# A change to a kernel

A Trainium2 kernel in raw Bass. Each change is traced through the code before it is run; then its result is given, and at the end why.

## The inputs

The reference program's inputs, by name, type and shape:

~~~text
x: float32 [4, 256, 256]
ctx_1024: float32 [4, 256, 128]
L0_xattn_in_proj_w: float32 [256, 128]
L0_xattn_conv_w: float32 [256, 4]
L0_xattn_conv_b: float32 [256]
L0_xattn_x_proj_w: float32 [40, 256]
L0_xattn_dt_proj_w: float32 [256, 8]
L0_xattn_dt_proj_b: float32 [256]
L0_xattn_A_log: float32 [256, 16]
L0_xattn_D: float32 [256]
L0_ffn_w_gate: float32 [1024, 256]
L0_ffn_w_up: float32 [1024, 256]
L0_ffn_w_down: float32 [256, 1024]
L1_xattn_in_proj_w: float32 [256, 128]
L1_xattn_conv_w: float32 [256, 1, 4]
L1_xattn_conv_b: float32 [256]
L1_xattn_x_proj_w: float32 [40, 256]
L1_xattn_dt_proj_w: float32 [256, 8]
L1_xattn_dt_proj_b: float32 [256]
L1_xattn_A_log: float32 [256, 16]
L1_xattn_D: float32 [256]
L1_ffn_gate_w: float32 [256, 8]
L1_ffn_w1: float32 [8, 256, 176]
L1_ffn_w3: float32 [8, 256, 176]
L1_ffn_w2: float32 [8, 176, 256]
~~~

## The kernel

This version passes the check below. Parts that the changes do not touch are left out, as marked.

~~~python
import numpy as np
import concourse.bass as bass
from concourse import mybir
from contextlib import ExitStack
P = 128
B, L, DX = 4, 256, 256
TOK = B * L
CH = 512
NB = CH // L
NCH = TOK // CH
TT = CH // P
DM, DI, DS, DR, DC = 128, 256, 16, 8, 4
HV = DI // P
EB = P // DS
# ... lines 15 to 20 left out
NE, EI = 8, 176
MOE = NE * EI
EPS = 1e-5
NPART = 3
PADW = DC - 1 + L
LEAD = 4
NDA, NHB = 5, 9
SUMLAG = 7
def tiles_of(p):
    return HID // P if p < NCH else MOE // P
def first_tile(p):
    return sum(tiles_of(i) for i in range(p))
def schedule():
    at = {}
    def put(slot, *step):
# ... lines 36 to 87 stand in the diff
def bank_uses():
    uses = []
# ... lines 90 to 107 stand in the diff
USE = bank_uses()
def build(nc, x, ctx_t, in_proj_t, channel, x_proj_t, dt_proj_t, a_log, w_gate_t, w_up_t, w_down_t,
          route_w, w1_t, w3_t, w2_t, sel_spread, sel_sum, perm, ident, sel_weight, small, out):
    f32, bf16, u32 = mybir.dt.float32, mybir.dt.bfloat16, mybir.dt.uint32
    ALU, ACT = mybir.AluOpType, mybir.ActivationFunctionType
    ctx = ExitStack()
    with ctx:
        def sb(name, shape, dt=f32):
            return ctx.enter_context(nc.sbuf_tensor(name, shape, dt))
        def sem(name):
            return ctx.enter_context(nc.semaphore(name))
        xs = sb("xs", [P, TOK // P, DX])
        ctxt = sb("ctxt", [P, TOK])
        inp = sb("inp", [P, 2, HV, P])
        chan = sb("chan", [P, 2, HV, 7])
        xpr = sb("xpr", [P, 2, HV, DR + 2 * DS])
# ... lines 124 to 129 left out
        hid = sb("hid", [P, MOE // P, CH])
# ... lines 131 to 135 left out
        sml = sb("sml", [P, NE + TT])
        sels = sb("sels", [NPART * 32, 4, P], bf16)
        selw = sb("selw", [NPART * NE, MOE], bf16)
        aneg = sb("aneg", [P, 2, BP])
        xbc = sb("xbc", [P, 2, HV, 2, EB, DS])
        dperm = sb("dperm", [P, 2, HV, P])
        xpad = sb("xpad", [P, HV, NB, PADW])
        conv = sb("conv", [P, HV, NB, L])
        u = sb("u", [P, 2, HV, CH])
        brep = sb("brep", [P, 2, CH])
# ... lines 146 to 155 stand in the diff
        hst = sb("hst", [P, NHB, CH])
        sz = sb("sz", [P, HV, CH])
        bns = [sb(f"bns{i}", [P, TT, 6]) for i in range(2)]
        mv = [sb(f"mv{i}", [P, TT, 2]) for i in range(2)]
        ve = [sb(f"ve{i}", [P, TT]) for i in range(2)]
        rstd = [sb(f"rstd{i}", [P, TT]) for i in range(2)]
        shift = sb("shift", [P, TT])
        xn = sb("xn", [P, TT, DX])
        xnt = sb("xnt", [P, KX, CH])
        th = sb("th", [P, 2, CH])
        lg = sb("lg", [P, TT, NE])
        top = sb("top", [P, TT, NE])
        tix = sb("tix", [P, TT, NE], u32)
# ... lines 169 to 177 left out
        whb = sb("whb", [P, TT, NPART, NE], bf16)
        wr = sb("wr", [P, TT, 2, NE])
        wprt = sb("wprt", [P, TT, NPART, NE])
        wts = sb("wts", [NPART * NE, CH], bf16)
        def bank(name):
            return ctx.enter_context(nc.psum_tensor(name, [P, CH], f32))
# ... lines 184 to 186 left out
        gen = [bank(f"gen{i}") for i in range(3)]
        in_ctx, in_sel, in_x, in_ffn, in_moe, in_w = (sem(n) for n in (
            "in_ctx", "in_sel", "in_x", "in_ffn", "in_moe", "in_w"))
        consts_made, a_exp, a_made = sem("consts_made"), sem("a_exp"), sem("a_made")
# ... lines 191 to 207 stand in the diff
        block = ctx.enter_context(nc.Block())
        NIN = {"ctx": 5, "sel": 4, "x": 1, "ffn": 3, "moe": 4}
        def full(eng, use):
            b, n = USE[use]
            eng.wait_ge(bank_full[b], n + 1)
            return gen[b]
        def free(ins, use):
            ins.then_inc(bank_read[USE[use][0]], 1)
# ... lines 216 to 228 stand in the diff
            for k in range(NPART):
                for s in range(4):
                    sync.dma_start(stack[32 * k:32 * k + 32, h, :, s, :],
                                   parts[32 * s:32 * s + 32, k, :, h, :]).then_inc(stacked[h], 16)
        @block.sync
        def _(sync):
            sync.dma_start(ctxt[:], ctx_t).then_inc(in_ctx, 16)
            sync.dma_start(inp[:], in_proj_t).then_inc(in_ctx, 16)
            sync.dma_start(chan[:], channel).then_inc(in_ctx, 16)
            sync.dma_start(xpr[:], x_proj_t).then_inc(in_ctx, 16)
# ... lines 239 to 243 left out
            sync.dma_start(xs[:], x).then_inc(in_x, 16)
            sync.dma_start(idn[:], ident).then_inc(in_moe, 16)
            sync.dma_start(sml[:], small).then_inc(in_moe, 16)
            sync.dma_start(selw32, sel_weight).then_inc(in_moe, 16)
            sync.dma_start(rw[:], route_w).then_inc(in_moe, 16)
# ... lines 249 to 260 left out
            for c in range(NCH):
                for i in range(2):
                    p = NCH + c
                    wait_read(sync, ("down", p, i))
                    t = TT * c + 2 * i
                    sync.dma_start(out[:, t:t + 2, :], xs[:, t:t + 2, :]).then_inc(stored, 16)
            sync.wait_ge(stored, 16 * 2 * NCH)
        @block.tensor
        def _(pe):
            def claim(use):
                b, n = USE[use]
                if n >= 1:
                    pe.wait_ge(bank_read[b], n)
                return gen[b]
            def done(ins, use):
                ins.then_inc(bank_full[USE[use][0]], 1)
            def project(p):
                lay, c = divmod(p, NCH)
                if p == 0:
                    pe.wait_ge(in_ctx, 16 * NIN["ctx"])
                for h in range(HV):
# ... lines 282 to 300 stand in the diff
                for h in range(HV):
                    ps = claim(("project_dt", p, h))
                    done(nc.tensor.matmul(ps[:], dtp[:, lay, h, :], dtlo[:], start=True, stop=True),
                         ("project_dt", p, h))
            def spread(k, quantity, banks, ready):
# ... lines 306 to 308 left out
                if i == 0:
                    pe.wait_ge(stacked[h], 16 * 4 * NPART * (p + 1))
                nc.tensor.matmul(banks[k % 2][:], sels[:, j, :], stack[:, h, quantity, s, :],
                                 start=True, stop=True).then_inc(ready, 1)
# ... lines 313 to 320 left out
            def sum_batch(m):
# ... lines 322 to 324 left out
                if s == 0:
                    if half >= 1:
                        pe.wait_ge(y_gated, half)
                    if m == 0:
                        pe.wait_ge(consts_made, 2)
# ... lines 330 to 332 left out
                for j in range(4):
                    last = nc.tensor.matmul(yps[32 * j:32 * j + 32, :], sely[:, s, :], hst[:, (4 * m + j) % NHB, :],
                                            start=False, stop=(s == 3), skip_group_check=True)
                last.then_inc(y_summed, 1)
            def turn_y(p):
                if p == 0:
                    pe.wait_ge(in_moe, 16 * NIN["moe"])
                pe.wait_ge(y_gated, 2 * (p + 1))
                for i in range(2):
                    ps = claim(("turn_y", p, i))
                    for t in range(2):
                        for h in range(HV):
                            last = nc.tensor.transpose(ps[:, t * DX + h * P:t * DX + (h + 1) * P],
                                                       sz[:, h, (2 * i + t) * P:(2 * i + t + 1) * P], idn[:])
                    done(last, ("turn_y", p, i))
            def turn_x(p):
                pe.wait_ge(ffn_normed, p + 1)
                for k in range(KX):
                    ps = claim(("turn_x", p, k))
                    for t in range(TT):
                        last = nc.tensor.transpose(ps[:, t * P:(t + 1) * P], xn[:, t, k * P:(k + 1) * P], idn[:])
                    done(last, ("turn_x", p, k))
            def route(p):
                for k in range(KX):
                    wait_read(pe, ("turn_x", p, k))
                ps = claim(("route", p))
                for t in range(TT):
                    for k in range(KX):
                        last = nc.tensor.matmul(ps[:, t * NE:(t + 1) * NE], xnt[:, k, t * P:(t + 1) * P],
                                                rw[:, k, :], start=(k == 0), stop=(k == KX - 1))
                done(last, ("route", p))
            def turn_w(p):
                pe.wait_ge(weights_made, p - NCH + 1)
                ps = claim(("turn_w", p))
                for t in range(TT):
                    last = nc.tensor.transpose(ps[0:NPART * NE, t * P:(t + 1) * P],
                                               wprt[:, t].rearrange("p k e -> p (k e)"), idn[:])
                done(last, ("turn_w", p))
            def gate_or_up(p, t, which):
                if which == "gate" and t == 0:
                    for k in range(KX):
                        wait_read(pe, ("turn_x", p, k))
                    if p == 0:
                        pe.wait_ge(in_ffn, 16 * NIN["ffn"])
# ... lines 377 to 379 left out
                ps = claim((which, p, t))
                for k in range(KX):
                    last = nc.tensor.matmul(ps[:], w[:, k, t * P:(t + 1) * P], xnt[:, k, :],
                                            start=(k == 0), stop=(k == KX - 1))
                done(last, (which, p, t))
            def weight(p, t):
                if t == 0:
                    wait_read(pe, ("turn_w", p))
                ps = claim(("weight", p, t))
                done(nc.tensor.matmul(ps[:], selw[:, t * P:(t + 1) * P], wts[:], start=True, stop=True),
                     ("weight", p, t))
            def down(p, t):
                n = tiles_of(p)
# ... lines 393 to 399 stand in the diff
                    last = nc.tensor.matmul(ps[:, o * DX:(o + 1) * DX], hid[:, k, t * P:(t + 1) * P],
                                            wc[:, k, :], start=(k == 0), stop=(k == n - 1))
                if o == 1:
                    done(last, ("down", p, i))
            for slot in SLOTS:
# ... lines 405 to 408 left out
                m, r = divmod(slot - SUMLAG, 4)
                if r == 0 and 0 <= m < NBLK // 4:
                    sum_batch(m)
                for kind, p, *at in AT.get(slot, []):
# ... lines 413 to 419 stand in the diff
                        turn_y(p)
                    elif kind == "turn_x":
                        turn_x(p)
                    elif kind == "route":
                        route(p)
                    elif kind == "turn_w":
                        turn_w(p)
                    elif kind == "gate":
# ... lines 428 to 435 stand in the diff
        def _(act):
            steps = [0]
            def then(ins):
                steps[0] += 1
                ins.then_inc(act_step, 1)
                act.wait_ge(act_step, steps[0])
            def pad(p):
                if p == 0:
                    act.wait_ge(zeroed, 1)
# ... lines 445 to 451 stand in the diff
            def conv_silu(p):
                lay = p // NCH
# ... lines 454 to 495 stand in the diff
                    act.wait_ge(a_made, 1)
                    act.wait_ge(zeroed, 2)
                if k >= NDA:
                    act.wait_ge(scanned, k - NDA + 1)
                act.wait_ge(delta_spread, k + 1)
                nc.scalar.activation(da[:, k % NDA, :, 1:], dps[k % 2][:].rearrange("p (b l) -> p b l", b=NB)[:, :, 1:],
                                     ACT.Exp, scale=aneg[:, p // NCH, b:b + 1]).then_inc(decayed, 1)
            def gate_silu(p):
                act.wait_ge(gate_shift, p + 1)
                if p >= 1:
                    full(act, ("turn_y", p - 1, 1))
                for t in range(TT):
                    b, h = divmod(t, HV)
                    nc.scalar.activation(sz[:, h, b * L:(b + 1) * L], xs[:, TT * (p % NCH) + t, :], ACT.Silu,
                                         bias=shift[:, t:t + 1], scale=rstd[0][:, t:t + 1]).then_inc(gate_ready, 1)
            def keep_xt(p):
                for k in range(KX):
                    ps = full(act, ("turn_x", p, k))
                    ins = nc.scalar.activation(xnt[:, k, :], ps[:], ACT.Copy)
                    free(ins, ("turn_x", p, k))
            def tanh(p, t):
# ... lines 517 to 523 stand in the diff
            for slot in SLOTS:
                if 0 <= slot + LEAD < NBLK:
                    decay(slot + LEAD)
                for kind, p, *at in AT.get(slot, []):
                    if kind == "pad":
                        pad(p)
# ... lines 530 to 542 stand in the diff
                        keep_xt(p)
                    elif kind == "tanh":
                        tanh(p, at[0])
                    elif kind == "route_exp":
                        act.wait_ge(routed, p - NCH + 1)
                        nc.scalar.activation(e21[:], d21[:], ACT.Exp).then_inc(route_expd, 1)
                    elif kind == "keep_w":
                        ps = full(act, ("turn_w", p))
                        ins = nc.scalar.activation(wts[:], ps[0:NPART * NE, :], ACT.Copy)
                        free(ins, ("turn_w", p))
        @block.vector
        def _(dve):
            steps = [0]
            def then(ins):
# ... lines 557 to 596 stand in the diff
                if k % BP == 0:
                    wait_read(dve, ("project_bc", p, 0))
                nc.vector.tensor_tensor(ups[k % 2][:], ups[k % 2][:], brep[:, p % 2, :], ALU.mult)\
                    .then_inc(weighted, 1)
            def scan(k):
# ... lines 602 to 605 left out
                nc.vector.tensor_tensor_scan(hst[:, k % NHB, :], da[:, k % NDA].rearrange("p b l -> p (b l)"),
                                             ups[k % 2][:], 0.0, ALU.mult, ALU.add).then_inc(scanned, 1)
            def gate_y(half):
                p, h = divmod(half, HV)
# ... lines 610 to 629 stand in the diff
                                               op0=ALU.mult, op1=ALU.mult).then_inc(gate_shift, 1)
            def add_y(p):
                c = p % NCH
                for i in range(2):
                    ps = full(dve, ("turn_y", p, i))
                    t = TT * c + 2 * i
                    rows = xs[:, t:t + 2, :].rearrange("p a b -> p (a b)")
# ... lines 637 to 670 stand in the diff
                rows = xs[:, t:t + 2, :].rearrange("p a b -> p (a b)")
                ins = nc.vector.tensor_tensor(rows, ps[:], rows, ALU.add)
                free(ins, ("down", p, i))
            def top2(p):
                ps = full(dve, ("route", p))
                ins = nc.vector.tensor_copy(lg[:].rearrange("p t e -> p (t e)"), ps[:, 0:TT * NE])
# ... lines 677 to 684 stand in the diff
                dve.wait_ge(route_expd, p - NCH + 1)
                then(nc.vector.tensor_scalar(s21[:], e21[:], 1.0, None, ALU.add))
                then(nc.vector.reciprocal(p1[:], s21[:]))
                then(nc.vector.tensor_tensor(p2[:], e21[:], p1[:], ALU.mult))
                for t in range(TT):
                    nc.vector.tensor_scalar(m1[:, t, :], sml[:, 0:NE], tif[:, t, 0:1], p1[:, t:t + 1],
                                            ALU.is_equal, ALU.mult)
                    ins = nc.vector.tensor_scalar(m2[:, t, :], sml[:, 0:NE], tif[:, t, 1:2], p2[:, t:t + 1],
                                                  ALU.is_equal, ALU.mult)
                then(ins)
                then(nc.vector.tensor_tensor(wtok[:], m1[:], m2[:], ALU.add))
                left = wtok[:]
                for k in range(NPART):
# ... lines 698 to 702 left out
            nc.vector.memset(xpad[:, :, :, 0:DC - 1], 0.0).then_inc(zeroed, 1)
# ... lines 704 to 711 left out
            ins.then_inc(consts_made, 1)
            dve.wait_ge(in_sel, 16 * NIN["sel"])
            nc.vector.tensor_copy(sels[:], sels32)
            for lay in range(2):
                for h in range(HV):
                    ins = nc.vector.tensor_scalar(dperm[:, lay, h, :], prm[:], chan[:, lay, h, 6:7], None, ALU.mult)
            ins.then_inc(consts_made, 1)
            dve.wait_ge(a_exp, 1)
            nc.vector.tensor_scalar(aneg[:], aneg[:], -1.0, None, ALU.mult).then_inc(a_made, 1)
            for slot in SLOTS:
# ... lines 722 to 726 left out
                if r == 0 and 0 <= half < NBLK // BH:
                    gate_y(half)
                if slot == 0:
# ... lines 730 to 745 stand in the diff
                        add_y(p)
                    elif kind == "ffn_norm":
                        ffn_norm(p)
                    elif kind == "top2":
# ... lines 750 to 757 stand in the diff
        def _(pool):
            def times_c(k):
                p = k // BP
                pool.wait_ge(scanned, k + 1)
                if k % BP == 0:
# ... lines 763 to 781 stand in the diff
    a = {k: np.ascontiguousarray(v) for k, v in inputs.items()}
    f = np.float32
    q = np.arange(P)
    chan_of_q = 32 * (q // 8 % 4) + 8 * (q // 32) + q % 8
    order = np.concatenate([h * P + chan_of_q for h in range(HV)])
    layers = ("L0_xattn_", "L1_xattn_")
    def stacked(name, lay_out):
        return np.stack([lay_out(a[n + name]) for n in layers])
    def rows(w):
        return w[order].reshape(HV, P, -1).transpose(1, 0, 2)
# ... lines 792 to 808 left out
        "route_w": k_tiles(a["L1_ffn_gate_w"]),
# ... lines 810 to 827 left out
~~~

## The check

Each version is built for the chip and then run in the instruction-level simulator with its race detector on. The run must end, and the outputs must be finite and agree with the reference within bounds. A version can fail by a data race, a semaphore race, a deadlock, NaN or inf, wrong values, a read of memory that it has not written, or a refusal by the build. The simulator fills memory that was never written with NaN and refuses most reads of bytes that still belong to an earlier tile. The race detector takes semaphore waits and drains, with what follows from them, as order. Queue order serves between TensorE's matmuls and transposes, except in the row-tile case below; on another engine it does not order a compute instruction's write after an earlier compute instruction's read, whatever the distance. It also counts as data races, when nothing orders them, two engines on one PSUM bank and 32-partition quadrant, reads included; two matmuls from different row tiles of one tiling mode into one bank and quadrant; and two Pool instructions in which different Q7 cores both read or both write the same 16 partitions, the cores being counted from each operand's start partition. A wait on an engine's compute instruction covers its earlier compute instructions. Most reads of SBUF or PSUM bytes last written under another tensor's name are refused, padding included.

## Change 1, to the kernel above

~~~diff
--- before.py
+++ after.py
@@ -36,52 +36,72 @@
         at.setdefault(slot, []).append(step)
     for p in range(NPASS):
         s = BP * (p - 1)
-        put(s + 0, "project", p)
-        put(s + 1, "pad", p)
-        put(s + 2, "conv", p, 0)
-        put(s + 3, "conv", p, 1)
-        put(s + 5, "conv_silu", p)
-        put(s + 6, "project_bc", p)
-        put(s + 7, "keep_bc", p)
-        put(s + 8, "project_dt", p)
-        put(s + 9, "dt_exp", p)
-        put(s + 10, "delta", p)
-        for q in range(2):
-            put(s + 11 + q, "hi", p, q)
-            put(s + 12 + q, "rest", p, q)
-            put(s + 13 + q, "mid", p, q)
-            put(s + 14 + q, "lo", p, q)
+        put(s - 12, "project", p)
+        put(s - 10, "pad", p)
+        for k in range(DC):
+            put(s - 8 + k, "tap", p, k)
+        put(s - 3, "conv_silu", p)
+        for i in range(3):
+            put(s - 1 + i, "project_bc", p, i)
+            put(s + 1 + i, "keep_bc", p, i)
+        put(s + 4, "project_dt", p)
+        put(s + 6, "dt_bias", p)
+        put(s + 7, "dt_abs", p)
+        put(s + 8, "dt_exp", p)
+        put(s + 9, "dt_ln", p)
+        put(s + 11, "round_up", p)
+        for h, k in ((0, s + 12), (1, s + 14)):
+            put(k, "lost", p, h)
+            put(k + 1 + h, "log_sum", p, h)
+            put(k + 2 + 2 * h, "delta", p, h)
+            put(k + 4 + 2 * h, "delta_u", p, h)
+        for (q, h), k in zip(((0, 0), (1, 0), (0, 1), (1, 1)), (s + 15, s + 17, s + 19, s + 21)):
+            put(k, "hi", p, q, h)
+            put(k + 2, "rest", p, q, h)
+            put(k + 3, "mid", p, q, h)
+            put(k + 5, "lo", p, q, h)
         s = BP * p
-        put(s + 3, "gate_stats", p)
-        put(s + 4, "gate_rstd", p)
-        put(s + 5, "gate_shift", p)
-        put(s + 6, "gate_silu", p)
+        put(s + 10, "gate_stats", p)
+        put(s + 11, "gate_aggr", p)
+        put(s + 12, "gate_rstd", p)
+        put(s + 14, "gate_shift", p)
+        put(s + 15, "gate_silu", p)
         s = BP * (p + 1)
-        put(s + 4, "turn_y", p)
-        put(s + 5, "add_y", p)
-        put(s + 6, "ffn_rstd", p)
-        put(s + 7, "ffn_norm", p)
-        put(s + 9, "turn_x", p)
-        put(s + 10, "keep_xt", p)
         moe = p >= NCH
-        if moe:
-            put(s + 11, "route", p)
-            put(s + 12, "top2", p)
-            put(s + 13, "route_exp", p)
-            put(s + 14, "route_w", p)
-            put(s + 15, "turn_w", p)
-            put(s + 16, "keep_w", p)
+        put(s + 7, "turn_y", p)
+        put(s + 8, "add_y", p)
+        put(s + 9, "ffn_stats", p)
+        put(s + 10, "ffn_aggr", p)
+        put(s + 11, "ffn_rstd", p)
+        put(s + 13, "ffn_norm", p)
+        put(s + 14, "turn_x", p)
+        put(s + 15, "keep_xt", p)
         n = tiles_of(p)
         for i in range(2 * n):
-            k = s + (16 + (i * 3) // 4 if moe else 11 + i)
+            k = s + 17 + i
             put(k, "gate" if i % 2 == 0 else "up", p, i // 2)
-            put(k + 1, "tanh" if i % 2 == 0 else "hidden", p, i // 2)
-        k = s + (32 if moe else 28)
+            if i % 2 == 0:
+                put(k + 1, "tanh", p, i // 2)
+                put(k + 1, "silu", p, i // 2)
+            else:
+                put(k + 1, "hidden", p, i // 2)
+        k = s + 17 + 2 * n + 1
+        if moe:
+            put(s + 17, "route", p)
+            put(s + 18, "top2", p)
+            put(s + 20, "route_exp", p)
+            put(s + 22, "route_w", p)
+            put(s + 24, "turn_w", p)
+            put(s + 25, "keep_w", p)
+            for t in range(n):
+                j = s + max(27 + t, 20 + 2 * t)
+                put(j, "weight", p, t)
+                put(j + 1, "weigh", p, t)
+            k = s + 20 + 2 * n
         for t in range(TT):
-            put(k + t, "down", p, t)
-        put(k + TT // 2, "add_down", p, 0)
-        put(k + TT, "add_down", p, 1)
-        put(k + TT, "store", p)
+            put(k + t + t // 2, "down", p, t)
+        put(k + 2, "add_down", p, 0)
+        put(k + 5, "add_down", p, 1)
     return at
 AT = schedule()
 SLOTS = range(min(AT), max(AT) + 1)
@@ -90,18 +110,10 @@
     for slot in SLOTS:
         for step in AT.get(slot, []):
             kind, p = step[0], step[1]
-            if kind in ("project", "project_dt"):
-                uses += [(kind, p, h) for h in range(HV)]
-            elif kind == "project_bc":
-                uses += [(kind, p, i) for i in range(3)]
-            elif kind in ("turn_y", "turn_x"):
-                uses += [(kind, p, h) for h in range(2)]
-            elif kind in ("route", "turn_w", "gate"):
+            if kind in ("project", "project_dt", "turn_y", "turn_x"):
+                uses += [(kind, p, i) for i in range(2)]
+            elif kind in ("project_bc", "route", "turn_w", "gate", "up", "weight"):
                 uses.append(step)
-            elif kind == "up":
-                uses.append(step)
-                if p >= NCH:
-                    uses.append(("weight",) + step[1:])
             elif kind == "down" and step[2] % 2 == 0:
                 uses.append(("down", p, step[2] // 2))
     return {u: (n % 3, n // 3) for n, u in enumerate(uses)}
@@ -146,10 +158,10 @@
         crep = sb("crep", [P, 2, CH])
         dtlo = sb("dtlo", [DR, CH])
         dtv = conv[:].rearrange("p h b l -> p (h b l)")
-        dta = sb("dta", [P, HV * CH])
         dtt = sb("dtt", [P, HV * CH])
         dtl = sb("dtl", [P, HV * CH])
-        val = sb("val", [P, 2, HV * CH])
+        dta = sb("dta", [P, HV * CH])
+        val = sb("val", [P, 2, HV, CH])
         parts = sb("parts", [P, NPART, 2, HV, CH], bf16)
         stack = sb("stack", [NPART * 32, HV, 2, 4, CH], bf16)
         da = sb("da", [P, NDA, NB, L])
@@ -191,17 +203,20 @@
         zeroed = sem("zeroed")
         bank_full = [sem(f"bank_full{i}") for i in range(3)]
         bank_read = [sem(f"bank_read{i}") for i in range(3)]
-        convolved, u_ready = sem("convolved"), sem("u_ready")
-        dt_ready, val_ready = sem("dt_ready"), sem("val_ready")
+        tapped, u_ready = sem("tapped"), sem("u_ready")
+        abs_ready, exp_ready, ln_ready, rounded, lost_ready, log_summed = (sem(n) for n in (
+            "abs_ready", "exp_ready", "ln_ready", "rounded", "lost_ready", "log_summed"))
+        delta_ready, delta_u_ready = sem("delta_ready"), sem("delta_u_ready")
         hi_ready, rest_ready, mid_ready, lo_ready = (sem(n) for n in (
             "hi_ready", "rest_ready", "mid_ready", "lo_ready"))
         stacked = [sem(f"stacked{h}") for h in range(HV)]
         delta_spread, decayed, u_spread, weighted, scanned, c_weighted, y_summed, y_gated = (sem(n) for n in (
             "delta_spread", "decayed", "u_spread", "weighted", "scanned", "c_weighted", "y_summed", "y_gated"))
-        gate_var, gate_rstd, gate_shift, gate_ready = (sem(n) for n in (
-            "gate_var", "gate_rstd", "gate_shift", "gate_ready"))
-        ffn_var, ffn_rstd, ffn_normed, tanh_ready = (sem(n) for n in (
-            "ffn_var", "ffn_rstd", "ffn_normed", "tanh_ready"))
+        stats_made, aggregated, var_ready, rstd_ready = (
+            [sem(f"{n}_{norm}") for norm in ("gate", "ffn")]
+            for n in ("stats_made", "aggregated", "var_ready", "rstd_ready"))
+        gate_shift, gate_ready, ffn_normed, tanh_ready = (sem(n) for n in (
+            "gate_shift", "gate_ready", "ffn_normed", "tanh_ready"))
         routed, route_expd, weights_made = (sem(n) for n in ("routed", "route_expd", "weights_made"))
         stored = sem("stored")
         act_step, dve_step, pool_step = sem("act_step"), sem("dve_step"), sem("pool_step")
@@ -216,13 +231,15 @@
         def wait_read(eng, use):
             b, n = USE[use]
             eng.wait_ge(bank_read[b], n + 1)
-        def wait_hidden(eng, n):
+        def tile_use(kind, n):
             p = max(i for i in range(NPASS) if first_tile(i) <= n)
-            wait_read(eng, ("up" if p < NCH else "weight", p, n - first_tile(p)))
+            return kind, p, n - first_tile(p)
+        def order(p, q, h):
+            return 4 * p + 2 * h + q + 1
         def stack_parts(sync, p, h):
-            sync.wait_ge(hi_ready, 2 * (p + 1))
-            sync.wait_ge(mid_ready, 2 * (p + 1))
-            sync.wait_ge(lo_ready, 2 * (p + 1))
+            sync.wait_ge(hi_ready, order(p, 1, h))
+            sync.wait_ge(mid_ready, order(p, 1, h))
+            sync.wait_ge(lo_ready, order(p, 1, h))
             if p >= 1:
                 sync.wait_ge(delta_spread, BP * (p - 1) + BH * (h + 1))
                 sync.wait_ge(u_spread, BP * (p - 1) + BH * (h + 1))
@@ -282,19 +299,18 @@
                     ps = claim(("project", p, h))
                     done(nc.tensor.matmul(ps[:], inp[:, lay, h, :], ctxt[:, c * CH:(c + 1) * CH],
                                           start=True, stop=True), ("project", p, h))
-            def project_bc(p):
+            def project_bc(p, i):
                 lay = p // NCH
-                pe.wait_ge(u_ready, 2 * (p + 1))
-                if p == 0:
-                    pe.wait_ge(consts_made, 1)
-                for i in range(3):
-                    ps = claim(("project_bc", p, i))
-                    for h in range(HV):
-                        lhs = (xbc[:, lay, h, i].rearrange("p c n -> p (c n)") if i < 2
-                               else xpr[:, lay, h, 0:DR])
-                        o = ps[:] if i < 2 else ps[0:DR, :]
-                        last = nc.tensor.matmul(o, lhs, u[:, p % 2, h, :], start=(h == 0), stop=(h == HV - 1))
-                    done(last, ("project_bc", p, i))
+                if i == 0:
+                    pe.wait_ge(u_ready, 2 * (p + 1))
+                    if p == 0:
+                        pe.wait_ge(consts_made, 1)
+                ps = claim(("project_bc", p, i))
+                for h in range(HV):
+                    lhs = xbc[:, lay, h, i].rearrange("p c n -> p (c n)") if i < 2 else xpr[:, lay, h, 0:DR]
+                    o = ps[:] if i < 2 else ps[0:DR, :]
+                    last = nc.tensor.matmul(o, lhs, u[:, p % 2, h, :], start=(h == 0), stop=(h == HV - 1))
+                done(last, ("project_bc", p, i))
             def project_dt(p):
                 lay = p // NCH
                 wait_read(pe, ("project_bc", p, 2))
@@ -393,7 +409,7 @@
                 i, o = divmod(t, 2)
                 if o == 0:
                     ps = claim(("down", p, i))
-                    wait_hidden(pe, first_tile(p) + n - 1)
+                    wait_read(pe, ("up" if p < NCH else "weight", p, n - 1))
                 else:
                     ps = gen[USE[("down", p, i)][0]]
                 for k in range(n):
@@ -413,7 +429,7 @@
                     if kind == "project":
                         project(p)
                     elif kind == "project_bc":
-                        project_bc(p)
+                        project_bc(p, at[0])
                     elif kind == "project_dt":
                         project_dt(p)
                     elif kind == "turn_y":
@@ -428,8 +444,8 @@
                         gate_or_up(p, at[0], "gate")
                     elif kind == "up":
                         gate_or_up(p, at[0], "up")
-                        if p >= NCH:
-                            weight(p, at[0])
+                    elif kind == "weight":
+                        weight(p, at[0])
                     elif kind == "down":
                         down(p, at[0])
         @block.scalar
@@ -445,7 +461,7 @@
                 for h in range(HV):
                     ps = full(act, ("project", p, h))
                     if p >= 1:
-                        act.wait_ge(convolved, 2 * (p - 1) + h + 1)
+                        act.wait_ge(tapped, DC * HV * p)
                     ins = nc.scalar.activation(xpad[:, h, :, DC - 1:], ps[:].rearrange("p (b l) -> p b l", b=NB),
                                                ACT.Copy)
                     free(ins, ("project", p, h))
@@ -454,42 +470,49 @@
                 if p >= 2:
                     act.wait_ge(y_summed, 8 * (p - 2) + 5)
                 for h in range(HV):
-                    act.wait_ge(convolved, 2 * p + h + 1)
+                    act.wait_ge(tapped, DC * HV * p + HV * (DC - 1) + h + 1)
                     nc.scalar.activation(u[:, p % 2, h, :], conv[:, h].rearrange("p b l -> p (b l)"), ACT.Silu,
                                          bias=chan[:, lay, h, 4:5]).then_inc(u_ready, 1)
-            def keep_bc(p):
-                if p >= 2:
+            def keep_bc(p, i):
+                if p >= 2 and i == 0:
                     act.wait_ge(weighted, BP * (p - 1))
+                if p >= 2 and i == 1:
                     act.wait_ge(c_weighted, BP * (p - 1))
-                for i, dst in enumerate((brep[:, p % 2, :], crep[:, p % 2, :], dtlo[:])):
-                    ps = full(act, ("project_bc", p, i))
-                    ins = nc.scalar.activation(dst, ps[:] if i < 2 else ps[0:DR, :], ACT.Copy)
-                    free(ins, ("project_bc", p, i))
+                ps = full(act, ("project_bc", p, i))
+                dst = (brep[:, p % 2, :], crep[:, p % 2, :], dtlo[:])[i]
+                free(nc.scalar.activation(dst, ps[:] if i < 2 else ps[0:DR, :], ACT.Copy), ("project_bc", p, i))
+            def dt_bias(p):
+                if p >= 1:
+                    act.wait_ge(delta_ready, 2 * p)
+                for h in range(HV):
+                    ps = full(act, ("project_dt", p, h))
+                    free(nc.scalar.activation(dtv[:, h * CH:(h + 1) * CH], ps[:], ACT.Identity,
+                                              bias=chan[:, p // NCH, h, 5:6]), ("project_dt", p, h))
+            def dt_abs(p):
+                for h in range(HV):
+                    wait_read(act, ("project_dt", p, h))
+                if p >= 1:
+                    act.wait_ge(lost_ready, 2 * p)
+                nc.scalar.activation(dtt[:], dtv, ACT.Abs).then_inc(abs_ready, 1)
             def dt_exp(p):
-                lay = p // NCH
+                act.wait_ge(abs_ready, p + 1)
+                nc.scalar.activation(dtt[:], dtt[:], ACT.Exp, scale=-1.0).then_inc(exp_ready, 1)
+            def dt_ln(p):
+                act.wait_ge(exp_ready, p + 1)
                 if p >= 1:
-                    act.wait_ge(val_ready, 2 * p)
-                for h in range(HV):
-                    ps = full(act, ("project_dt", p, h))
-                    ins = nc.scalar.activation(dtv[:, h * CH:(h + 1) * CH], ps[:], ACT.Identity,
-                                               bias=chan[:, lay, h, 5:6])
-                    free(ins, ("project_dt", p, h))
-                for h in range(HV):
-                    wait_read(act, ("project_dt", p, h))
-                then(nc.scalar.activation(dta[:], dtv, ACT.Abs))
-                then(nc.scalar.activation(dtt[:], dta[:], ACT.Exp, scale=-1.0))
-                nc.scalar.activation(dtl[:], dtt[:], ACT.Ln, bias=1.0).then_inc(dt_ready, 1)
-            def hi(p, q):
-                act.wait_ge(val_ready, 2 * p + q + 1)
+                    act.wait_ge(log_summed, 2 * p)
+                nc.scalar.activation(dtl[:], dtt[:], ACT.Ln, bias=1.0).then_inc(ln_ready, 1)
+            def hi(p, q, h):
+                if q == 0:
+                    act.wait_ge(delta_ready, 2 * p + h + 1)
+                else:
+                    act.wait_ge(delta_u_ready, 2 * p + h + 1)
                 if p >= 1:
-                    for h in range(HV):
-                        act.wait_ge(stacked[h], 16 * 4 * NPART * p)
-                nc.scalar.activation(parts[:, 0, q].rearrange("p h t -> p (h t)"), val[:, q, :], ACT.Copy)\
-                    .then_inc(hi_ready, 1)
-            def mid(p, q):
-                act.wait_ge(rest_ready, 2 * p + q + 1)
-                nc.scalar.activation(parts[:, 1, q].rearrange("p h t -> p (h t)"), val[:, q, :], ACT.Copy)\
-                    .then_inc(mid_ready, 1)
+                    act.wait_ge(stacked[h], 16 * 4 * NPART * p)
+                nc.scalar.activation(parts[:, 0, q, h, :], val[:, q, h, :], ACT.Copy).then_inc(hi_ready, 1)
+            def mid(p, q, h):
+                act.wait_ge(rest_ready, order(p, q, h))
+                nc.scalar.activation(parts[:, 1, q, h, :], val[:, q, h, :], ACT.Copy).then_inc(mid_ready, 1)
             def decay(k):
                 p, b = divmod(k, BP)
                 if k == 0:
@@ -517,7 +540,7 @@
                 n = first_tile(p) + t
                 ps = full(act, ("gate", p, t))
                 if n >= 2:
-                    wait_hidden(act, n - 2)
+                    wait_read(act, tile_use("up", n - 2))
                 nc.scalar.activation(th[:, n % 2, :], ps[:], ACT.Tanh, scale=0.5).then_inc(tanh_ready, 1)
             act.wait_ge(in_sel, 16 * NIN["sel"])
             nc.scalar.activation(aneg[:], alog[:], ACT.Exp).then_inc(a_exp, 1)
@@ -530,13 +553,19 @@
                     elif kind == "conv_silu":
                         conv_silu(p)
                     elif kind == "keep_bc":
-                        keep_bc(p)
+                        keep_bc(p, at[0])
+                    elif kind == "dt_bias":
+                        dt_bias(p)
+                    elif kind == "dt_abs":
+                        dt_abs(p)
                     elif kind == "dt_exp":
                         dt_exp(p)
+                    elif kind == "dt_ln":
+                        dt_ln(p)
                     elif kind == "hi":
-                        hi(p, at[0])
+                        hi(p, *at)
                     elif kind == "mid":
-                        mid(p, at[0])
+                        mid(p, *at)
                     elif kind == "gate_silu":
                         gate_silu(p)
                     elif kind == "keep_xt":
@@ -557,40 +586,31 @@
                 steps[0] += 1
                 ins.then_inc(dve_step, 1)
                 dve.wait_ge(dve_step, steps[0])
-            def taps(p, h):
-                lay = p // NCH
-                wait_read(dve, ("project", p, h))
+            def tap(p, k):
+                for h in range(HV):
+                    w = chan[:, p // NCH, h, k:k + 1]
+                    if k == 0:
+                        wait_read(dve, ("project", p, h))
+                        if p >= 1:
+                            dve.wait_ge(delta_ready, 2 * (p - 1) + h + 1)
+                        ins = nc.vector.tensor_scalar(conv[:, h], xpad[:, h, :, 0:L], w, None, ALU.mult)
+                    else:
+                        dve.wait_ge(tapped, DC * HV * p + HV * (k - 1) + h + 1)
+                        ins = nc.vector.scalar_tensor_tensor(out=conv[:, h], in0=xpad[:, h, :, k:k + L], scalar=w,
+                                                             in1=conv[:, h], op0=ALU.mult, op1=ALU.add)
+                    ins.then_inc(tapped, 1)
+            def round_up(p):
+                dve.wait_ge(exp_ready, p + 1)
                 if p >= 1:
-                    dve.wait_ge(u_ready, 2 * (p - 1) + h + 1)
-                then(nc.vector.tensor_scalar(conv[:, h], xpad[:, h, :, 0:L], chan[:, lay, h, 0:1], None, ALU.mult))
-                for k in range(1, DC):
-                    ins = nc.vector.scalar_tensor_tensor(out=conv[:, h], in0=xpad[:, h, :, k:k + L],
-                                                         scalar=chan[:, lay, h, k:k + 1], in1=conv[:, h],
-                                                         op0=ALU.mult, op1=ALU.add)
-                    if k < DC - 1:
-                        then(ins)
-                    else:
-                        ins.then_inc(convolved, 1)
-            def delta(p):
-                dve.wait_ge(dt_ready, p + 1)
+                    dve.wait_ge(delta_ready, 2 * p)
+                nc.vector.tensor_scalar(dta[:], dtt[:], 1.0, -1.0, ALU.add, ALU.add).then_inc(rounded, 1)
+            def delta(p, h):
+                dve.wait_ge(log_summed, 2 * p + h + 1)
                 if p >= 1:
-                    dve.wait_ge(mid_ready, 2 * p)
-                then(nc.vector.tensor_scalar(dta[:], dtt[:], 1.0, -1.0, ALU.add, ALU.add))
-                then(nc.vector.tensor_tensor(dta[:], dtt[:], dta[:], ALU.subtract))
-                then(nc.vector.tensor_tensor(dta[:], dta[:], dtl[:], ALU.add))
-                then(nc.vector.scalar_tensor_tensor(out=val[:, 0, :], in0=dtv, scalar=0.0, in1=dta[:],
-                                                    op0=ALU.max, op1=ALU.add))
-                nc.vector.tensor_tensor(val[:, 1, :], val[:, 0, :], u[:, p % 2].rearrange("p h t -> p (h t)"),
-                                        ALU.mult).then_inc(val_ready, 2)
-            def rest_of(p, q):
-                dve.wait_ge(hi_ready, 2 * p + q + 1)
-                nc.vector.tensor_tensor(val[:, q, :], val[:, q, :], parts[:, 0, q].rearrange("p h t -> p (h t)"),
-                                        ALU.subtract).then_inc(rest_ready, 1)
-            def lo(p, q):
-                dve.wait_ge(mid_ready, 2 * p + q + 1)
-                nc.vector.tensor_tensor(parts[:, 2, q].rearrange("p h t -> p (h t)"), val[:, q, :],
-                                        parts[:, 1, q].rearrange("p h t -> p (h t)"),
-                                        ALU.subtract).then_inc(lo_ready, 1)
+                    dve.wait_ge(lo_ready, order(p - 1, 0, h))
+                nc.vector.scalar_tensor_tensor(out=val[:, 0, h, :], in0=dtv[:, h * CH:(h + 1) * CH], scalar=0.0,
+                                               in1=dta[:, h * CH:(h + 1) * CH], op0=ALU.max, op1=ALU.add)\
+                    .then_inc(delta_ready, 1)
             def times_b(k):
                 p = k // BP
                 dve.wait_ge(u_spread, k + 1)
@@ -610,20 +630,25 @@
                 dve.wait_ge(y_summed, 4 * half + 4)
                 dve.wait_ge(gate_ready, TT * (p + 1))
                 nc.vector.tensor_tensor(sz[:, h, :], yps[:], sz[:, h, :], ALU.mult).then_inc(y_gated, 1)
-            def stats(which, tiles):
-                for i, t in enumerate(tiles):
-                    then(nc.vector.bn_stats(bns[which][:, i, :], xs[:, t, :]))
-                    then(nc.vector.bn_aggr(mv[which][:, i, :], bns[which][:, i, :]))
-                return nc.vector.tensor_scalar(ve[which][:], mv[which][:, :, 1], EPS, None, ALU.add)
+            def stats(which, c):
+                for i in range(TT):
+                    nc.vector.bn_stats(bns[which][:, i, :], xs[:, TT * c + i, :]).then_inc(stats_made[which], 1)
+            def aggregate(which, n):
+                for i in range(TT):
+                    dve.wait_ge(stats_made[which], TT * n + i + 1)
+                    nc.vector.bn_aggr(mv[which][:, i, :], bns[which][:, i, :]).then_inc(aggregated[which], 1)
+                dve.wait_ge(aggregated[which], TT * (n + 1))
+                nc.vector.tensor_scalar(ve[which][:], mv[which][:, :, 1], EPS, None, ALU.add)\
+                    .then_inc(var_ready[which], 1)
             def gate_stats(p):
                 if p == 0:
                     dve.wait_ge(in_x, 16 * NIN["x"])
                 if p >= NCH:
                     for i in range(2):
                         wait_read(dve, ("down", p - NCH, i))
-                stats(0, range(TT * (p % NCH), TT * (p % NCH + 1))).then_inc(gate_var, 1)
+                stats(0, p % NCH)
             def gate_shift_of(p):
-                dve.wait_ge(gate_rstd, p + 1)
+                dve.wait_ge(rstd_ready[0], p + 1)
                 if p >= 1:
                     dve.wait_ge(gate_ready, TT * p)
                 nc.vector.scalar_tensor_tensor(out=shift[:], in0=mv[0][:, :, 0], scalar=-1.0, in1=rstd[0][:],
@@ -637,34 +662,35 @@
                     dve.wait_ge(gate_ready, TT * (p + 1))
                     ins = nc.vector.tensor_tensor(rows, ps[:], rows, ALU.add)
                     free(ins, ("turn_y", p, i))
+            def ffn_stats(p):
                 for i in range(2):
                     wait_read(dve, ("turn_y", p, i))
-                stats(1, range(TT * c, TT * (c + 1))).then_inc(ffn_var, 1)
+                stats(1, p % NCH)
             def ffn_norm(p):
                 c = p % NCH
-                dve.wait_ge(ffn_rstd, p + 1)
+                dve.wait_ge(rstd_ready[1], p + 1)
                 for t in range(TT):
                     ins = nc.vector.tensor_scalar(xn[:, t, :], xs[:, TT * c + t, :], mv[1][:, t, 0:1],
                                                   rstd[1][:, t:t + 1], ALU.subtract, ALU.mult)
                 ins.then_inc(ffn_normed, 1)
-            def hidden(p, t):
+            def silu(p, t):
                 n = first_tile(p) + t
                 dve.wait_ge(tanh_ready, n + 1)
                 ps = full(dve, ("gate", p, t))
                 ins = nc.vector.scalar_tensor_tensor(out=th[:, n % 2, :], in0=th[:, n % 2, :], scalar=1.0, in1=ps[:],
                                                      op0=ALU.add, op1=ALU.mult)
                 free(ins, ("gate", p, t))
+            def hidden(p, t):
+                n = first_tile(p) + t
                 wait_read(dve, ("gate", p, t))
                 ps = full(dve, ("up", p, t))
-                dst = th[:, n % 2, :] if p >= NCH else hid[:, t, :]
-                ins = nc.vector.scalar_tensor_tensor(out=dst, in0=th[:, n % 2, :], scalar=0.5, in1=ps[:],
+                ins = nc.vector.scalar_tensor_tensor(out=hid[:, t, :], in0=th[:, n % 2, :], scalar=0.5, in1=ps[:],
                                                      op0=ALU.mult, op1=ALU.mult)
                 free(ins, ("up", p, t))
-                if p >= NCH:
-                    wait_read(dve, ("up", p, t))
-                    ps = full(dve, ("weight", p, t))
-                    ins = nc.vector.tensor_tensor(hid[:, t, :], ps[:], th[:, n % 2, :], ALU.mult)
-                    free(ins, ("weight", p, t))
+            def weigh(p, t):
+                wait_read(dve, ("up", p, t))
+                ps = full(dve, ("weight", p, t))
+                free(nc.vector.tensor_tensor(hid[:, t, :], ps[:], hid[:, t, :], ALU.mult), ("weight", p, t))
             def add_down(p, i):
                 ps = full(dve, ("down", p, i))
                 t = TT * (p % NCH) + 2 * i
@@ -677,8 +703,11 @@
                 free(ins, ("route", p))
                 wait_read(dve, ("route", p))
                 for t in range(TT):
-                    then(nc.vector.max(top[:, t, :], lg[:, t, :]))
-                    then(nc.vector.max_index(tix[:, t, :], top[:, t, :], lg[:, t, :]))
+                    ins = nc.vector.max(top[:, t, :], lg[:, t, :])
+                then(ins)
+                for t in range(TT):
+                    ins = nc.vector.max_index(tix[:, t, :], top[:, t, :], lg[:, t, :])
+                then(ins)
                 then(nc.vector.tensor_copy(tif[:], tix[:, :, 0:2]))
                 nc.vector.tensor_tensor(d21[:], top[:, :, 1], top[:, :, 0], ALU.subtract).then_inc(routed, 1)
             def route_weights(p):
@@ -730,16 +759,20 @@
                     dve.wait_ge(in_moe, 16 * NIN["moe"])
                     nc.vector.tensor_copy(selw[:], selw32).then_inc(consts_made, 1)
                 for kind, p, *at in AT.get(slot, []):
-                    if kind == "conv":
-                        taps(p, at[0])
+                    if kind == "tap":
+                        tap(p, at[0])
+                    elif kind == "round_up":
+                        round_up(p)
                     elif kind == "delta":
-                        delta(p)
-                    elif kind == "rest":
-                        rest_of(p, at[0])
-                    elif kind == "lo":
-                        lo(p, at[0])
+                        delta(p, at[0])
                     elif kind == "gate_stats":
                         gate_stats(p)
+                    elif kind == "gate_aggr":
+                        aggregate(0, p)
+                    elif kind == "ffn_stats":
+                        ffn_stats(p)
+                    elif kind == "ffn_aggr":
+                        aggregate(1, p)
                     elif kind == "gate_shift":
                         gate_shift_of(p)
                     elif kind == "add_y":
@@ -750,8 +783,12 @@
                         top2(p)
                     elif kind == "route_w":
                         route_weights(p)
+                    elif kind == "silu":
+                        silu(p, at[0])
                     elif kind == "hidden":
                         hidden(p, at[0])
+                    elif kind == "weigh":
+                        weigh(p, at[0])
                     elif kind == "add_down":
                         add_down(p, at[0])
         @block.gpsimd
@@ -763,19 +800,56 @@
                     wait_read(pool, ("project_bc", p, 1))
                 nc.gpsimd.tensor_tensor(hst[:, k % NHB, :], hst[:, k % NHB, :], crep[:, p % 2, :], ALU.mult)\
                     .then_inc(c_weighted, 1)
-            def power(which, var, ready, n):
-                pool.wait_ge(var, n + 1)
+            def power(which, n):
+                pool.wait_ge(var_ready[which], n + 1)
                 if n == 0 and which == 0:
                     pool.wait_ge(in_moe, 16 * NIN["moe"])
-                nc.gpsimd.tensor_tensor(rstd[which][:], ve[which][:], sml[:, NE:NE + TT], ALU.pow).then_inc(ready, 1)
+                nc.gpsimd.tensor_tensor(rstd[which][:], ve[which][:], sml[:, NE:NE + TT], ALU.pow)\
+                    .then_inc(rstd_ready[which], 1)
+            def lost(p, h):
+                pool.wait_ge(rounded, p + 1)
+                part = slice(h * CH, (h + 1) * CH)
+                nc.gpsimd.tensor_tensor(dta[:, part], dtt[:, part], dta[:, part], ALU.subtract).then_inc(lost_ready, 1)
+            def log_sum(p, h):
+                pool.wait_ge(ln_ready, p + 1)
+                pool.wait_ge(lost_ready, 2 * p + h + 1)
+                part = slice(h * CH, (h + 1) * CH)
+                nc.gpsimd.tensor_tensor(dta[:, part], dta[:, part], dtl[:, part], ALU.add).then_inc(log_summed, 1)
+            def delta_u(p, h):
+                pool.wait_ge(delta_ready, 2 * p + h + 1)
+                pool.wait_ge(u_ready, 2 * p + h + 1)
+                if p >= 1:
+                    pool.wait_ge(lo_ready, order(p - 1, 1, h))
+                nc.gpsimd.tensor_tensor(val[:, 1, h, :], val[:, 0, h, :], u[:, p % 2, h, :], ALU.mult)\
+                    .then_inc(delta_u_ready, 1)
+            def rest(p, q, h):
+                pool.wait_ge(hi_ready, order(p, q, h))
+                if q == 0:
+                    pool.wait_ge(delta_u_ready, 2 * p + h + 1)
+                nc.gpsimd.tensor_tensor(val[:, q, h, :], val[:, q, h, :], parts[:, 0, q, h, :], ALU.subtract)\
+                    .then_inc(rest_ready, 1)
+            def lo(p, q, h):
+                pool.wait_ge(mid_ready, order(p, q, h))
+                nc.gpsimd.tensor_tensor(parts[:, 2, q, h, :], val[:, q, h, :], parts[:, 1, q, h, :], ALU.subtract)\
+                    .then_inc(lo_ready, 1)
             for slot in SLOTS:
                 if 0 <= slot < NBLK:
                     times_c(slot)
                 for kind, p, *at in AT.get(slot, []):
                     if kind == "gate_rstd":
-                        power(0, gate_var, gate_rstd, p)
+                        power(0, p)
                     elif kind == "ffn_rstd":
-                        power(1, ffn_var, ffn_rstd, p)
+                        power(1, p)
+                    elif kind == "lost":
+                        lost(p, at[0])
+                    elif kind == "log_sum":
+                        log_sum(p, at[0])
+                    elif kind == "delta_u":
+                        delta_u(p, at[0])
+                    elif kind == "rest":
+                        rest(p, *at)
+                    elif kind == "lo":
+                        lo(p, *at)
 def kernel(**inputs):
     import concourse.bacc as bacc
     from concourse.bass_utils import run_bass_kernel_spmd
~~~

### Trace

**Step 1. Hunks in order.**
1. `schedule`: new slots and finer steps; `store` dropped.
2. `bank_uses`: `project_bc` per `i`, `weight` a step of its own; rotation over `gen[0..2]`.
3. `dta` moved; `val` becomes `[P, 2, HV, CH]`.
4. New semaphores `tapped`, `abs_ready` to `log_summed`, `delta_ready`, `delta_u_ready`, and per-norm lists.
5. `tile_use`, `order`; `stack_parts` waits.
6. TensorE: `project_bc(p, i)`, the `down` wait, dispatch.
7. ScalarE: `pad`, `conv_silu`, `keep_bc`, `dt_*`, `hi`, `mid`, `tanh`, dispatch.
8. VectorE: `tap`, `round_up`, `delta`, split `stats`, `silu`/`hidden`/`weigh`, `top2`, dispatch.
9. GpSimd: `power`, `lost`, `log_sum`, `delta_u`, `rest`, `lo`.

**Step 2. Constants.** `NCH` = 2, `TT` = 4, `HV` = 2. `divmod(p, NCH)` over two layers gives `NPASS` = 4. `BP`, `BH` and `HID` are left out. `gate_y` waits for four batches of four blocks per half, so `BH` = 16 and `BP` = 32. Expert passes have n = 1408/128 = 11. The old dense schedule put 2n steps between s+11 and s+28, so dense n is at most 8.

**Step 3. `order` against increment order.** With s = 32(p-1), `hi` stands at s+15 (0,0), s+17 (1,0), s+19 (0,1), s+21 (1,1); `order` gives 4p+1 to 4p+4, which matches. `rest`, `mid` and `lo` are shifted uniformly and keep that sequence.

**Step 4. Can the delta chain deadlock?** For h=0: `lost` s+12, `log_sum` s+13, `delta` s+14, `delta_u` s+16. For h=1: s+14, s+16, s+18, s+20. Consumers: `hi(0,0)` s+15 needs `delta` s+14; `hi(1,0)` s+17 needs `delta_u` s+16; `hi(0,1)` s+19 needs s+18; `hi(1,1)` s+21 needs s+20. `rest(0,0)` s+17 needs `delta_u` s+16. The last `lo` is at s+26, before `decay(32p)` at s+28. Every producer precedes its consumer by slot. The placement of `stack_parts` on the sync queue is left out.

**Step 5. `conv`, which `dtv` aliases.** `tap` k=0 waits `delta_ready >= 2(p-1)+h+1`, the last reader of `dtv` half h; `delta` follows `dt_abs` through `exp_ready`, `rounded`, `lost_ready`, `log_summed`. In slots, `tap(p,0)` is at s-8, which is s'+24 of the previous pass, after `delta` at s'+18. `tapped` counts 8 per pass as k-major, h-minor: k=1,h=0 waits 8p+1; `conv_silu` waits 8p+7 and 8p+8; `pad` waits 8p. Does `dt_bias` overwrite `conv` before `conv_silu` has read it? It waits on `project_dt`, which follows `project_bc(p,0)` and its `u_ready >= 2(p+1)`. Ordered.

**Step 6. `dtt`, `dtl`, `dta`.** `dt_abs(p)` writes `dtt` after `lost_ready >= 2p`, which covers `lost` and, through `rounded`, `round_up` of p-1. `dt_ln(p-1)` also reads `dtt` on ScalarE. `dt_bias(p)` waits `delta_ready >= 2p`, which follows `log_summed` and thus `ln_ready`, closing that. `dt_ln` writes `dtl` after `log_summed >= 2p`. `round_up` writes `dta` after `delta_ready >= 2p`. The arithmetic is unchanged: t − ((t+1)−1) + ln(1+t) + max(x,0).

**Step 7. `val`, `parts`, `u`.** `delta` overwrites `val[:,0,h]` after `lo_ready >= order(p-1,0,h)`; `lo` follows `mid`, `rest`, `hi` and `delta_u`. `rest(q=0)` overwrites `val[:,0,h]` only after `delta_u_ready`. `mid` and `lo` write `parts` after `hi`, which waits `stacked[h]`; those DMAs waited on `lo_ready`. `conv_silu(p)` rewrites `u[:, p%2]`, read by `delta_u(p-2)`: `y_summed >= 8(p-2)+5` follows scans of half 1, hence `stacked[1]`, `lo` and `delta_u(p-2,1)`. All new Pool operands are SBUF, start at partition 0 and span 128 partitions, so cores agree. The Trainium skill, "GPSIMD Engine Reference", says consecutive Pool instructions are no barrier between cores; each dependent Pool pair here has a semaphore (`lost_ready`, `delta_u_ready`). The Trainium skill does not say whether a mixed fp32/bf16 `tensor_tensor` is refused on GpSimd.

**Step 8. `xnt` across passes.** With s = 32(p+1), `keep_xt(p+1)` is at s+47. `up(p, n-1)` is at s+17+2n-1, s+38 for n = 11. `keep_xt` waits on `turn_x(p+1)` at s+46, later in TensorE's queue, so the reads are covered. `hid`: `down(p)` for n = 11 runs s+42, 43, 45, 46; `hidden(p+1,0)` at s+51 waits on `up(p+1,0)`, a later matmul. Sound.

**Step 9. `xs` across layers.** `gate_stats(p)` at 32p+10 needs `add_down(p-2)`, dense: k = 32(p-1)+18+2n, second add at k+5 = 32p−9+2n. For n ≤ 8 that is at most 32p+7, before 32p+10. No cycle on VectorE.

**Step 10. Bank rotation.** A use waits for the use three earlier to be freed. In expert passes `weight(t)` is at s+27..30 for t=0..3, then s+31 (t=4), 32, 33, 34 (t=7), 36, 38, 40; `weigh` is one slot later and needs `hidden(t)` at s+19+2t, against s+28+t or s+21+2t: earlier in each case. Could a claim wait on a later slot's reader? A slot-ordered cycle arises if TensorE blocks at slot x on a free at slot y ≥ x whose engine first needs TensorE work queued behind that claim.
Long-lived uses: `project` x−12 freed at −10, `project_bc` two slots, `project_dt` s+4 freed at s+6, `down` two slots. For FFN pass p, the front of pass p+2 has base s, and that of p+3 has base s+32. For p=0 (s=32): `project(3)` at 52 with `up(0,1)` at 52. The put order makes p=0 steps first: uses gate(0,1)@51, up(0,1)@52, project h0, h1@52, gate(0,2)@53, up@54. Project h1 claims the bank of gate(0,1), freed by `silu` at 52; gate(0,2)@53 claims the bank of up(0,1), freed at 53; up(0,2)@54 claims project h0, freed by `pad` at 54 on ScalarE. ScalarE at 54 runs `tanh(0,2)` first, needing only gate@53, then `pad`, needing `tapped >= 24`, long met. gate(0,3)@55 takes project h1. TensorE waits on VectorE at 53: VectorE's `scan`/`times_b` before it need spreads already issued or issued ahead in that slot. The order of those lines within a slot is left out.
`project_bc(3)` at 63–65 is freed at 65–67; dense gates end at 48+2n ≤ 64, `down` starts ≤ 66. For n = 8: up@64, bc1@64, bc2@65, down@66: bc2 claims bc0 (63; sequence bc0, up, bc1, bc2), freed by `keep_bc` at slot 65, where ScalarE first runs `decay(69)`, needing a spread that precedes the steps in TensorE's slot if `LEAD` matches. `keep_bc` waits `weighted >= 64`, about slot 63. `down`@66 takes up's bank. `project_dt`@68 and `down`@69: dt h0 takes bc2, dt h1 takes down0's bank, freed by `add_down` at 68; down1@69 then takes bc2's predecessor rotation: sequence bc2, down0, dt0, dt1, down1 gives dt1→bc2, down1→down0. Corrected, each is freed by 68.
Expert passes: route@s+17 with gate0; up0@18; gate1@19 claims gate0; up1@20 claims route, freed at 18. `turn_w`@24, freed 25. At s+27: gate5, weight0; s+28: up5, weight1 claims gate5's bank, freed by `silu` at 28; s+29: gate6 claims weight0, weight2 claims up5, freed at 29. Same-slot dependencies only.

**Step 11. `th`, statistics, `top2`.** `tanh` n waits `hidden` n−2, now the last reader of that `th` slot. `bns`/`mv` reuse: `stats(0)` of p rewrites `bns` read by `bn_aggr` of p−1, covered by `dve.wait_ge(aggregated...)`. `mv[0]` was read by `gate_shift(p-1)`; later VectorE self-waits (`aggregated[1]`, `stats_made`) on later instructions cover it. `ve` was read by `power`, covered by `rstd_ready` waits. `rstd[0]` rewrite against `gate_silu(p-1)`: `gate_y` waited `gate_ready` earlier on VectorE. `gate_y` of half 2p needs `gate_silu` at 32p+15, while its batches end near 32p+19. `top2` waits after each group of four.

**Step 12. Weighing.** No printed line yields a race, miscount or cycle. The riskiest accesses are `dt_bias` and `tap` on the aliased `conv`, closed by `u_ready` and `delta_ready`, and the same-slot bank claims, which depend on unprinted slot order. The mixed-dtype Pool operands remain an open risk. The forecast is a pass.

Verdict before the run: it passes the check (chance of passing: 66 in 100).

### Result

The version passed the check.

## Why change 1 passed

A near version deadlocked:

~~~text
DeadlockException: Deadlock detected!
simulate(): machine quiescent with 25 timeline(s) still parked — deadlock:
  core 0 I-1236: parked on SemWait { wait: SyncWait { sync_type: semaphore, id: 136, ant_name: Some("scanned"), wait_mode: sem_ge_imm, wait_value: Some(121), wait_reg: None }, receive_overhead_ns: 29 }
  core 0 I-208: parked on SemWait { wait: SyncWait { sync_type: semaphore, id: 115, ant_name: Some("bank_read2"), wait_mode: sem_ge_imm, wait_value: Some(38), wait_reg: None }, receive_overhead_ns: 0 }
[cut]
~~~

From that version to this one (the hunks that bear on the fault; 5 others are left out):

~~~diff
--- before.py
+++ after.py
@@ -228,7 +232,7 @@
             b, n = USE[use]
             eng.wait_ge(bank_read[b], n + 1)
-        def wait_hidden(eng, n):
+        def tile_use(kind, n):
             p = max(i for i in range(NPASS) if first_tile(i) <= n)
-            wait_read(eng, ("up" if p < NCH else "weight", p, n - first_tile(p)))
+            return kind, p, n - first_tile(p)
         def order(p, q, h):
             return 4 * p + 2 * h + q + 1
@@ -537,5 +541,5 @@
                 ps = full(act, ("gate", p, t))
                 if n >= 2:
-                    wait_hidden(act, n - 2)
+                    wait_read(act, tile_use("up", n - 2))
                 nc.scalar.activation(th[:, n % 2, :], ps[:], ACT.Tanh, scale=0.5).then_inc(tanh_ready, 1)
             act.wait_ge(in_sel, 16 * NIN["sel"])
~~~

The place most likely to break is the wait in `tanh`, now `wait_read(act, tile_use("up", n - 2))`. It is met by `hidden`, the last reader of that `th` slot, at s+15+2t, before `tanh` at s+18+2t.

The rule: a wait must not need an instruction queued behind it on the same engine. The Trainium skill, "PSUM — Partial Sum Buffer", states that ScalarE's queue is strict FIFO; the slots come from the code.

The near version kept `wait_hidden(act, n - 2)`, which names `"weight"` in expert passes. With p=2, s=96, `tanh(2,2)` at slot 118 waits for `weigh(2,0)` at 124. That needs `weight(2,0)`, which waits on `keep_w`, at 121 on ScalarE behind the blocked `tanh`. In the original kernel `hidden` itself freed `weight`, and `keep_w` at s+16 came before the first `tanh` at s+17.

The cut message shows only two parked waits, likely bystanders. VectorE would stop at its wait on `tanh_ready` for that tile (in the printed code, `silu(2,2)` at slot 118), so `scanned` never reaches 121. I-208 is likely the sync queue's wait for `("down", 2, 0)`: with 8 dense tiles (inferred) that is use 113, giving `bank_read2` at 38. Restoring only that wait: not run.

The trace in hindsight. The forecast was right. Step 11 held the deciding line, "`tanh` n waits `hidden` n−2", but only as protection of `th`; it never checked that wait's slot order, and step 12 ranked other risks higher.

Step 10's "dt h0 takes bc2, dt h1 takes down0's bank" is false: dt h0 takes bc1's bank, dt h1 takes bc2's, down1 takes down0's. The step corrected the last two itself. Its claim that `tanh(0,2)` needs "only gate@53" is also false: `tanh(0,2)` waits as well for `hidden(0,0)` at slot 51, through the very wait that decides this case.

Step 2 inferred `BP`, `BH` and the dense tile count; steps 4 and 10 rested on left-out lines (placement of `stack_parts`, order within a slot). The result shows that the left-out lines and the mixed-dtype GpSimd operands hold no fault for the build and simulator, not for the chip; the constants stay inferred.

To carry over. When a fused step is split and part of it is moved to later slots, recompute every wait that names the moved part. Follow each wait's producers back and check that none sits behind the waiter on the waiter's own engine queue.
